# Causal attention layer followed by a Sinkhorn-routed two-expert feed-forward block

A Trainium2 kernel in Tile, and a series of changes to it. Each change is traced through the code, then its result is given.

The kernel walks `units` of attention work: TensorE computes scores, `row_max` finds row maxima up to `LEAD` = 44 steps ahead, and `attend` accumulates the weighted values in the single "ac" PSUM slot. Generators for projection, `finish`, `route` and `scatter` sit in `Lane` queues, and each attention step gives every lane a budget that it spends in first-in, first-out order. `route` picks two experts per token, and `scatter` writes one four-word entry per pair into the DRAM list `pairs`, which starts out filled with entries that point at spare rows of `results`. The expert phase reads its lists from `pairs`, gathers rows of `x1_rows` and runs the expert matmuls. Data dependencies and slot releases are tracked from the order in which the code issues accesses, except where `apart` declares that there is none.

## The inputs

The reference program's inputs, by name, type and shape:

~~~text
L0_attn_x: float32 [4, 1024, 256]
L0_attn_Wq_down: float32 [256, 1024]
L0_attn_Wk_down: float32 [256, 1024]
L0_attn_Wv_down: float32 [256, 1024]
L0_attn_Wq_up_c: float32 [64, 8]
L0_attn_Wq_up_e: float32 [64, 8]
L0_attn_Wk_up_c: float32 [64, 8]
L0_attn_Wk_up_e: float32 [64, 8]
L0_attn_Wv_up: float32 [64, 16]
L0_attn_Wc: float32 [256, 256]
L0_ffn_router_w: float32 [8, 256]
L0_ffn_router_b: float32 [8]
L0_ffn_temperature: float32 [1]
L0_ffn_wg: float32 [8, 256, 512]
L0_ffn_wp: float32 [8, 256, 512]
L0_ffn_wo: float32 [8, 512, 256]
~~~

## The kernel

This version passes the check below. Parts that the changes do not touch are left out, as marked.

~~~python
import math
from contextlib import ExitStack
import concourse.bass as bass
import concourse.tile as tile
from concourse import mybir
from concourse.masks import make_identity
from concourse._compat import with_exitstack
F32 = mybir.dt.float32
F32R = mybir.dt.float32r
BF16 = mybir.dt.bfloat16
I32 = mybir.dt.int32
AF = mybir.ActivationFunctionType
ALU = mybir.AluOpType
AX = mybir.AxisListType
N_MX, N_ST, N_BG = (3,2,2)
R_BUFS, X1_BUFS, PT_BUFS, SIDE = (1,2,3,0.035)
EO = 6
SIDE3 = 0.2
BUD3 = ((8,0,8,0),(4,4,8,8))
YB = 2
XG = 2
SCAT, SCAT3 = 2.0, 1.0
DZ = 3
HB = 6
SURE = 3
NMX = 1
NDV = 2
HOLE = (0,8)
PR = (200,0,0)
LEAD = 44
PSUM = bass.MemoryType.PSUM
DRAM = bass.MemoryType.DRAM
P = 128
EPS_LN = 1e-5
EPS_GATE = 1e-8
MASKED = -1e30
SINKHORN_ITERS = 3
# ... lines 38 to 54 left out
):
    nc = tc.nc
    B, T, C = x_in.shape
    DH = ups_in.shape[2] // 2
    DHE = DH // 2
    H = C // DH
    E, _, FF = wg_in.shape
    NB = T // P
    CC = C // P
    HG = 4
    NG = H // HG
    QC = 512
    NQC = T // QC
    BPQ = QC // P
    VW = DH + 1
    SLOT = 32
    NROW = 6 * DH
    NFC = FF // P
    scale = 1.0 / math.sqrt(DH)
    BT = B * T
    ER = 512
    SR = 256
    REGION = BT + SR
    NOVER = (2 * BT - 4 * ER + 2 * (SR - 1)) // SR
    NLIST = (E - 1) * REGION + 2 * ER + NOVER * SR
    NLIST += -NLIST % P
    const = ctx.enter_context(tc.tile_pool(name="const", bufs=1))
    sinkp = ctx.enter_context(tc.tile_pool(name="sinkp", bufs=2))
    small = ctx.enter_context(tc.tile_pool(name="small", bufs=4))
    ps_mx = ctx.enter_context(tc.tile_pool(name="ps_mx", bufs=N_MX, space=PSUM))
    ps_st = ctx.enter_context(tc.tile_pool(name="ps_st", bufs=N_ST, space=PSUM))
    ps_bg = ctx.enter_context(tc.tile_pool(name="ps_bg", bufs=N_BG, space=PSUM))
    ps_ac = ctx.enter_context(tc.tile_pool(name="ps_ac", bufs=1, space=PSUM))
    dram = ctx.enter_context(tc.tile_pool(name="dram", bufs=1, space=DRAM))
    work = ctx.enter_context(tc.tile_pool(name="work", bufs=1))
    actx = ctx.enter_context(ExitStack())
    attn = actx.enter_context(tc.tile_pool(name="attn", bufs=1, side="right"))
    exps = actx.enter_context(tc.tile_pool(name="exps", bufs=PT_BUFS, side="right"))
    pctx = ctx.enter_context(ExitStack())
    proj = pctx.enter_context(tc.tile_pool(name="proj", bufs=1))
    def mx_tile(name):
        return ps_mx.tile([P, QC], F32, tag="mx", name=name)
    def bg_tile(name):
        return ps_bg.tile([P, QC], F32, tag="bg", name=name)
    def st_tile(name):
        return ps_st.tile([P, QC], F32, tag="st", name=name)
    turn = [0]
    def any_tile(name):
        turn[0] += 1
        return (mx_tile, bg_tile, mx_tile, st_tile, bg_tile, mx_tile, st_tile)[turn[0] % 7](name)
    nc.scalar.preload_act_table_set("natural_log_exp_and_others")
    NST = 3
    qs = [attn.tile([P, NQC, HG, QC], BF16, name=f"qs{i}") for i in range(NST)]
    ks = [attn.tile([P, NQC, HG, QC], BF16, name=f"ks{i}") for i in range(NST)]
    va = [attn.tile([P, NB, H * VW + SLOT - VW], F32, name=f"va{i}") for i in range(2)]
# ... lines 110 to 112 left out
    ups = small.tile([P, 3, 2 * DH], F32, tag="up", name="ups", bufs=1)
# ... lines 114 to 116 left out
    def load_x(b, half):
        t = proj.tile([P, CC, QC], F32, tag="x_half", name=f"xh{b}_{half}")
        nc.sync.dma_start(
            out=t, in_=x_t[b, :, half * QC : (half + 1) * QC].rearrange("(c p) t -> p c t", p=P)
        )
        x_half[b, half] = t
    load_x(0, 0)
    nc.sync.dma_start(out=down[1], in_=downs[1])
    rope = proj.tile([P, 4, T], F32, name="rope")
# ... lines 126 to 129 left out
            nc.sync.dma_start(out=down[2], in_=downs[2])
    ident = const.tile([P, P], F32, name="ident")
    make_identity(nc, ident)
    ident_b = const.tile([P, P], BF16, name="ident_b")
    nc.vector.tensor_copy(ident_b, ident)
    mask = const.tile([P, P], BF16, name="mask")
    nc.gpsimd.memset(mask, 0.0)
    nc.gpsimd.affine_select(
        out=mask, in_=mask, pattern=[[-1, P]], compare_op=ALU.is_ge, fill=MASKED, base=0, channel_multiplier=1,
    )
    reach = const.tile([P, P], F32, name="reach")
    nc.gpsimd.memset(reach, -MASKED)
    nc.gpsimd.affine_select(
        out=reach, in_=reach, pattern=[[1, P]], compare_op=ALU.is_ge, fill=0.0, base=0, channel_multiplier=-1,
    )
    neg_half = const.tile([P, BPQ], F32, name="neg_half")
    nc.gpsimd.memset(neg_half, -0.5)
    for i in range(NST):
        nc.gpsimd.memset(ks[i][NROW : NROW + 2], 1.0)
    for t in va:
        nc.gpsimd.memset(t, 1.0)
    wqk_h = proj.tile([P, CC, 4 * P], F32R, name="wqk_h")
    wqk_l = proj.tile([P, CC, 4 * P], F32R, name="wqk_l")
    wv_h = proj.tile([P, CC, C], F32R, name="wv_h")
    wv_l = proj.tile([P, CC, C], F32R, name="wv_l")
    wc_sb = const.tile([P, CC, C], F32, name="wc_sb")
    rwT = const.tile([P, CC, E], F32, name="rwT")
    rb_sb = const.tile([P, E], F32, name="rb_sb")
    rtemp = const.tile([P, 1], F32, name="rtemp")
    def split(hi, lo, src, sub=None):
        nc.scalar.copy(hi, src)
        (sub or nc.vector).tensor_tensor(lo, src, hi.bitcast(F32), ALU.subtract)
    def mm3(ps, terms):
        n = len(terms)
        for i, (sh, sl, mh, ml) in enumerate(terms):
            nc.tensor.matmul(ps, lhsT=sh, rhs=mh, start=(i == 0), stop=False)
            nc.tensor.matmul(ps, lhsT=sh, rhs=ml, start=False, stop=False)
            nc.tensor.matmul(ps, lhsT=sl, rhs=mh, start=False, stop=(i == n - 1))
    for n in range(3):
        acc = any_tile(f"weffT{n}")
# ... lines 170 to 175 left out
        wT = proj.tile([P, QC], F32, tag="r", name=f"wT{n}", bufs=R_BUFS)
# ... lines 177 to 194 left out
    WAIT = -1.0
    attended = {}
    parts = {}
    def project(b, half, tile_):
        if half == 0:
            parts[b] = dram.tile([2, NQC, 3, DH, H, QC], BF16, name=f"parts{b}", tag="parts", bufs=2)
# ... lines 201 to 205 left out
        hi = proj.tile([P, CC, QC], F32R, tag="xT_h", name=f"xT_h{n}")
        lo = proj.tile([P, CC, QC], F32R, tag="xT_l", name=f"xT_l{n}")
# ... lines 208 to 212 left out
        def chunk(k):
            ps = tile_(f"qk_ps{n}_{k}")
            cut = slice(k * P, (k + 1) * P)
            mm3(ps, [(wqk_h[:, c, cut], wqk_l[:, c, cut], hi[:, c], lo[:, c]) for c in range(CC)])
            return ps
        def store(k, src, sub, rows):
            lv = proj.tile([P, 3, QC], BF16, tag=f"lv{k}", name=f"lv{n}_{k}")
            nc.scalar.copy(lv[:, 0], src)
            r = proj.tile([P, QC], F32, tag="r", name=f"r{n}_{k}", bufs=R_BUFS)
# ... lines 222 to 238 left out
        for o in range(2):
            t1 = proj.tile([P, QC], F32, tag="t1", name=f"t1_{n}_{o}", bufs=R_BUFS)
            nc.vector.tensor_tensor(t1, pair[o], rope[:, 2 * o, cols], ALU.mult)
            t2 = proj.tile([P, QC], F32, tag="t2", name=f"t2_{n}_{o}", bufs=R_BUFS)
# ... lines 243 to 266 left out
    def stack(unit, g):
        b, gs, qcs = unit
        i = units.index(unit) % NST
        def of(tiles, h, half):
            return tiles[i][:, gs.index(g) if qcs == (0,) else half, h]
        return (lambda h, half: of(qs, h, half)), (lambda h, half: of(ks, h, half))
    queued = [None]
    def load_stack(unit, halves=None):
        b, gs, qcs = unit
        i = units.index(unit) % NST
        for gi, g in enumerate(gs):
            heads = slice(g * HG, (g + 1) * HG)
            for c, qk_parts in enumerate(((0, 0), (0, 1), (0, 2), (1, 0), (1, 1), (2, 0))):
                for qk, tiles in enumerate((qs, ks)):
                    wanted = halves or (range(qcs[-1] + 1) if qk else qcs)
                    f0, f1 = wanted[0], wanted[-1] + 1
                    s0 = gi if qcs == (0,) else f0
                    rows = tiles[i][:NROW].rearrange("(d c) f h t -> d c f (h t)", c=6)
                    queued[0] = nc.sync.dma_start(
                        out=rows[:, c, s0 : s0 + f1 - f0],
                        in_=parts[b][qk, f0:f1, qk_parts[qk], :, heads].rearrange("f d h t -> d f (h t)"),
                    )
    def row_max(unit):
        b, gs, qcs = unit
        for g, half in [(g, qc) for g in gs for qc in qcs]:
            q, k = stack(unit, g)
            n = f"{b}_{g}_{half}"
            mx = work.tile([P, NQC, HG * BPQ], F32, tag="mx", name=f"mx{n}", bufs=2)
            mx_of = mx.rearrange("p f (h t) -> p f h t", t=BPQ)
            def scores(ps, h, t, kc, w, first, last):
                nc.tensor.matmul(
                    ps, lhsT=q(h, half)[:NROW, t * P : (t + 1) * P], rhs=k(h, kc)[:NROW, :w],
                    start=first, stop=last,
                )
            def diagonal_steps():
                for t in range(BPQ):
                    w = (t + 1) * P
                    m = QC // w
                    for h0 in range(0, HG, m):
                        ps = mx_tile(f"s{n}_{h0}_{t}")[:, : m * w]
                        each = ps.rearrange("p (h k) -> p h k", k=w)
                        for j in range(m):
                            scores(each[:, j], h0 + j, t, half, w, j == 0, False)
                            if j < m - 1:
                                yield
                        nc.tensor.matmul(
                            each[:, :, w - P :], lhsT=ident_b, rhs=mask.unsqueeze(1).to_broadcast([P, m, P]),
                            start=False, stop=True,
                        )
                        nc.vector.tensor_reduce(mx_of[:, half, h0 : h0 + m, t], each, AX.X, ALU.max)
                        yield
            diag = diagonal_steps()
            for h in range(HG):
                for t in range(BPQ):
                    for kc in range(half):
                        ps = mx_tile(f"s{n}_{h}_{t}_{kc}")
                        scores(ps, h, t, kc, QC, True, True)
                        nc.vector.tensor_reduce(mx_of[:, kc, h, t : t + 1], ps, AX.X, ALU.max)
                        yield
                    yield next(diag, None)
            for _ in diag:
                pass
            for j in range(1, half + 1):
                nc.vector.tensor_tensor(mx[:, 0], mx[:, 0], mx[:, j], ALU.max)
            R = HG * BPQ
            tp = mx_tile(f"mxT{n}")
            nc.tensor.transpose(tp[:R, :P], mx[:, 0], ident)
            nm = work.tile([R, 2, P], BF16, tag="nm", name=f"nm{n}", bufs=2)
            nc.scalar.activation(nm[:, 0], tp[:R, :P], AF.Copy, scale=-1.0)
            nc.vector.scalar_tensor_tensor(nm[:, 1], tp[:R, :P], -1.0, nm[:, 0], ALU.mult, ALU.subtract)
            i = units.index(unit) % NST
            at = gs.index(g) if qcs == (0,) else half
            for j in range(2):
                nc.scalar.dma_start(
                    out=qs[i][NROW + j : NROW + j + 1, at].rearrange("o h t -> o (h t)"), in_=nm[:, j]
                )
            yield 0
    yT = {}
    late_pool = [None]
    hole = [False]
    diagonal = [None]
    def in_turn(ins):
        if diagonal[0] is not None:
            tc.add_manual_dep(
                ins.ins, diagonal[0].ins.name,
                mybir.DependencyInfo(mybir.DependencyClass.NoSync, mybir.DependencyReason.SCHED_ONLY),
                reason="the attention goes first",
            )
    def attend(unit):
        b, gs, qcs = unit
        for g in gs:
            if qcs == (0,):
                y = late_pool[0].tile([P, QC], F32, name=f"yT{b}_{g}_0")
            else:
                y = work.tile([P, T], F32, tag=f"yT{g}", name=f"yT{b}_{g}", bufs=2 if g == 0 else 1)
# ... lines 362 to 365 left out
        def values(g, qc, kb, lo, pT):
            nkb = (qc + 1) * BPQ
            if kb == 0:
                acc[g, qc] = ps_ac.tile([P, QC], F32, tag="ac", name=f"y{b}_{g}_{qc}")
            for h in (HG - 1, *range(HG - 1)):
                at = (g * HG + h) * VW
                nc.tensor.matmul(
                    acc[g, qc][SLOT * h : SLOT * (h + 1), lo:], lhsT=va[b % 2][:, kb, at : at + SLOT],
                    rhs=pT[:, h, lo:], start=(kb == 0), stop=(kb == nkb - 1),
                )
            if kb == nkb - 1:
                nc.scalar.copy(yT[b, g, qc], acc[g, qc])
        for g, qc in [(g, qc) for g in gs for qc in qcs]:
            q, k = stack(unit, g)
            for kb in range((qc + 1) * BPQ):
                lo = max(0, kb * P - qc * QC)
                n = f"{b}_{g}_{qc}_{kb}"
                pT = exps.tile([P, HG, QC], F32, tag="pT", name=f"pT{n}")
# ... lines 384 to 418 left out
    pairs = dram.tile([NLIST, 4], I32, name="pairs")
    results = dram.tile([BT + ER, C], F32, name="results")
    x1_rows = dram.tile([BT, C], F32, name="x1_rows")
    rank = const.tile([P, E], F32, name="rank")
    base = const.tile([P, E], F32, name="base")
    floor = const.tile([P, E], F32, name="floor")
    for e in range(E):
        nc.gpsimd.memset(rank[:, e : e + 1], float(E - e))
        nc.gpsimd.memset(base[:, e : e + 1], float(e * REGION))
        nc.gpsimd.memset(floor[:, e : e + 1], float(e * REGION + ER))
    ones = const.tile([P, P], F32, name="ones")
    nc.gpsimd.memset(ones, 1.0)
    ones_b = const.tile([P, P], BF16, name="ones_b")
    nc.gpsimd.memset(ones_b, 1.0)
    before = const.tile([P, P], BF16, name="before")
    nc.gpsimd.memset(before, 1.0)
    nc.gpsimd.affine_select(
        out=before, in_=before, pattern=[[1, P]], compare_op=ALU.is_gt,
        fill=0.0, base=0, channel_multiplier=-1,
    )
    slot_i = const.tile([1, NOVER], I32, name="slot_i")
    nc.gpsimd.iota(slot_i, pattern=[[1, NOVER]], base=0, channel_multiplier=0)
    slot_no = const.tile([1, NOVER], F32, name="slot_no")
    nc.gpsimd.tensor_copy(slot_no, slot_i)
    def prepare():
        behind = ExitStack()
        behind.enter_context(tc.issue_after(queued[0].ins))
        nc.sync.dma_start(out=wc_sb, in_=wc_in.rearrange("(c p) m -> p c m", p=P))
        PER = NLIST // P
        none = exps.tile([P, HG * QC], F32, tag="pT", name="none")[:, :C]
        nc.vector.memset(none, 0)
        no_pair = exps.tile([P, HG * QC], F32, tag="pT", name="no_pair")
        no_pair = no_pair[:, : 4 * PER].bitcast(I32).rearrange("p (n w) -> p n w", w=4)
        nc.gpsimd.iota(no_pair[:, :, 3], pattern=[[1, PER]], base=0, channel_multiplier=PER)
        nc.vector.tensor_single_scalar(no_pair[:, :, 0], no_pair[:, :, 3], ER - 1, ALU.bitwise_and)
        nc.vector.tensor_single_scalar(no_pair[:, :, 1], no_pair[:, :, 0], BT, ALU.bitwise_or)
        nc.vector.memset(no_pair[:, :, 2:4], 0)
        nc.gpsimd.dma_start(out=pairs.rearrange("(p n) w -> p n w", p=P), in_=no_pair)
        nc.gpsimd.dma_start(
            out=results[BT:].rearrange("(n p) c -> p n c", p=P),
            in_=none.unsqueeze(1).to_broadcast([P, ER // P, C]),
        )
        nc.sync.dma_start(out=rwT, in_=router_w.rearrange("(c p) e -> p c e", p=P))
        nc.sync.dma_start(out=rb_sb, in_=router_b.partition_broadcast(P))
        nc.sync.dma_start(out=rtemp, in_=temperature.partition_broadcast(P))
        nc.vector.tensor_scalar_max(rtemp, rtemp, 0.1)
        nc.vector.reciprocal(rtemp, rtemp)
        behind.close()
        yield 0.2
    def layernorm(x, n):
        mv = small.tile([P, BPQ, 2], F32, tag="mv", name=f"mv_{n}", bufs=2)
        for i in range(BPQ):
            st = small.tile([P, 6], F32, tag="bnst", name=f"bnst_{n}_{i}")
            nc.vector.bn_stats(st, x[:, i, :])
            nc.vector.bn_aggr(mv[:, i, :], st)
        rstd = small.tile([P, BPQ], F32, tag="rstd", name=f"rstd_{n}", bufs=2)
# ... lines 475 to 481 left out
    def apart(what, kind, ins, others):
        seen = no_deps.setdefault(what, {})
        for o in others:
            for i in seen.get(o, ()):
                tc.declare_no_dep(ins.ins, i, reason="they touch rows of their own")
        seen.setdefault(kind, []).append(ins.ins)
    logits = {}
    def early_pool():
        return tc.tile_pool(name="early", bufs=1, reuse_waits="tile")
    def ffn_pool():
        return tc.tile_pool(name="ffn", bufs=1, side="right", reuse_waits="tile")
    def finish(b, halves=range(NQC), alone=False):
        if b not in logits:
            logits[b] = sinkp.tile([P, NB, E], F32, tag="lg", name=f"lg{b}")
        lg = logits[b]
        for half in halves:
            n = f"{b}_{half}"
            x1 = work.tile([P, BPQ, C], F32, tag="x1", name=f"x1_{n}", bufs=X1_BUFS)
# ... lines 500 to 503 left out
            yns, zTs, pos, xTs, rts = {}, {}, {}, {}, {}
            def own_tile(name):
                turn[0] += 1
                if alone and turn[0] % 3 == 0:
                    return ps_ac.tile([P, QC], F32, tag="ac", name=name)
                return bg_tile(name)
            def f_normal(i):
                tp = (any_tile if alone else bg_tile)(f"yt_ps{n}_{i}")
                for g in range(NG):
                    nc.tensor.transpose(
                        tp[:, g * P : (g + 1) * P], yT[b, g, half][:, i * P : (i + 1) * P], ident
                    )
                yv = tp.rearrange("p (h s) -> p h s", s=SLOT)
                rec = small.tile([P, H], F32, tag="rec", name=f"rec{n}_{i}")
                nc.vector.reciprocal(rec, yv[:, :, DH])
                yn = yns[i] = work.tile([P, H, DH], F32, tag="yn", name=f"yn{n}_{i}", bufs=YB)
                nc.vector.tensor_tensor(
                    yn, yv[:, :, :DH], rec.unsqueeze(2).to_broadcast([P, H, DH]), ALU.mult
                )
            def f_turn(i, src, of, name):
                if i % 2 == 0:
                    of[i // 2] = own_tile(f"{name}_ps{n}_{i}")
                tp = of[i // 2][:, i % 2 * C : (i % 2 + 1) * C]
                for c in range(CC):
                    nc.tensor.transpose(tp[:, c * P : (c + 1) * P], src[:, c * P : (c + 1) * P], ident)
                pool, bufs = (early, BPQ) if alone else (work, YB)
                zT = zTs[i] = pool.tile([P, CC, P], F32, tag="zT", name=f"{name}{n}_{i}", bufs=bufs)
                nc.scalar.copy(zT, tp.rearrange("p (c n) -> p c n", c=CC))
            def f_out(i):
                if i % 2 == 0:
                    pos[i // 2] = own_tile(f"po{n}_{i}")
                po = pos[i // 2][:, i % 2 * C : (i % 2 + 1) * C]
                for c in range(CC):
                    nc.tensor.matmul(
                        po, lhsT=zTs[i][:, c, :], rhs=wc_sb[:, c, :], start=(c == 0), stop=(c == CC - 1)
                    )
                nc.vector.tensor_tensor(x1[:, i, :], x1[:, i, :], po, ALU.add)
            def f_score(i):
                if not rts:
                    rts[0] = own_tile(f"rt{n}")
                for c in range(CC):
                    nc.tensor.matmul(
                        rts[0][:, i * E : (i + 1) * E], lhsT=zTs[i][:, c, :], rhs=rwT[:, c, :],
                        start=(c == 0), stop=(c == CC - 1),
                    )
# ... lines 549 to 586 left out
    def per_block(ap):
        return ap.unsqueeze(2).to_broadcast([P, NB, E])
    def per_expert(ap):
        return ap.unsqueeze(1).to_broadcast([P, NB, E])
    def route(b):
        lg = logits[b]
        def tiny(name):
            return sinkp.tile([P, NB], F32, tag=name, name=f"{name}{b}")
        def wide(name):
            return sinkp.tile([P, NB, E], F32, tag=name, name=f"{name}{b}")
        for it in range(SINKHORN_ITERS):
# ... lines 598 to 613 left out
            pm = sinkp.tile([P, E], F32, tag="sk_pm", name=f"sk_pm{b}_{it}")
# ... lines 615 to 623 left out
            es = sinkp.tile([P, E], F32, tag="sk_es", name=f"sk_es{b}_{it}")
# ... lines 625 to 627 left out
            nm = sinkp.tile([E, 1], F32, tag="sk_nm", name=f"sk_nm{b}_{it}")
            nc.vector.tensor_reduce(nm, tp[:E, :P], AX.X, ALU.max, negate=True)
            yield 0.0
            wt = sinkp.tile([E, P], F32, tag="sk_wt", name=f"sk_wt{b}_{it}")
            nc.scalar.activation(wt, tp[:E, :P], AF.Exp, bias=nm)
            dm = sinkp.tile([E, E], F32, tag="sk_dm", name=f"sk_dm{b}_{it}")
            nc.vector.tensor_scalar(dm, ident[:E, :E], nm, None, ALU.mult)
            yield 0.0
            ws = sinkp.tile([E, P], F32, tag="sk_ws", name=f"sk_ws{b}_{it}")
            ct = sinkp.tile([E, 1], F32, tag="sk_ct", name=f"sk_ct{b}_{it}")
# ... lines 638 to 642 left out
            cl = sinkp.tile([E, 1], F32, tag="sk_cl", name=f"sk_cl{b}_{it}")
            nc.scalar.activation(cl, ct, AF.Ln)
            yield 0.0
            dg = sinkp.tile([E, E], F32, tag="sk_dg", name=f"sk_dg{b}_{it}")
# ... lines 647 to 693 left out
        ent = sinkp.tile([P, NB, 2, 4], I32, tag="ent", name=f"ent{b}")
# ... lines 695 to 704 left out
        both = sinkp.tile([P, NB, E], BF16, tag="so_m", name=f"so_m{b}")
        nc.vector.tensor_tensor(both, picks[0], picks[1], ALU.add)
        yield 0.0
        sums = sinkp.tile([P, E], F32, tag="so_s", name=f"so_s{b}")
        nc.vector.tensor_reduce(sums, both.rearrange("p n e -> p e n"), AX.X, ALU.add)
        mf = both.rearrange("p n e -> p (n e)")
        NE = NB * E
        ps = bg_tile(f"so_ps{b}")
        nc.tensor.matmul(ps[:, :NE], lhsT=before, rhs=mf, start=True, stop=False)
        for n in range(1, NB):
            nc.tensor.matmul(
                ps[:, n * E : NE], lhsT=ones_b, rhs=mf[:, : NE - n * E], start=False, stop=(n == NB - 1)
            )
        nc.tensor.matmul(ps[:, NE : NE + E], lhsT=ones, rhs=sums, start=True, stop=True)
        pos = wide("so_p")
        nc.vector.tensor_tensor(
            pos, ps[:, :NE].rearrange("p (n e) -> p n e", e=E),
            base.unsqueeze(1).to_broadcast([P, NB, E]), ALU.add,
        )
        yield 0.0
        nc.vector.tensor_tensor(base, base, ps[:, NE : NE + E], ALU.add)
        if b == B - 2:
            nc.vector.tensor_tensor(base, base, floor, ALU.max)
        at = sinkp.tile([P, 2, NB], F32, tag="so_a", name=f"so_a{b}")
        for k in range(2):
            nc.vector.tensor_tensor(picks[k], picks[k], pos, ALU.mult)
        yield 0.0
        for k in range(2):
            nc.vector.tensor_reduce(at[:, k], picks[k], AX.X, ALU.add)
        yield 0.0
        ati = sinkp.tile([P, 2, NB], I32, tag="so_i", name=f"so_i{b}")
        nc.vector.tensor_copy(ati, at)
        yield 0.0
        places.add(f"S{b}", scatter(b, ent, ati))
    def scatter(b, ent, ati):
        for n in range(NB):
            for k in range(2):
                while not hole[0]:
                    yield WAIT
                ins = nc.gpsimd.indirect_dma_start(
                    out=pairs[:, :],
                    out_offset=bass.IndirectOffsetOnAxis(ap=ati[:, k, n : n + 1], axis=0),
                    in_=ent[:, n, k, :], in_offset=None,
                )
                in_turn(ins)
                apart("pairs", "last" if b == B - 1 else "write", ins, ("last", "write", "early"))
                yield SCAT3 if b == B - 2 else SCAT
    def tab(name, shape):
        return small.tile([1, *shape], F32, tag=name, name=name, bufs=1)
    shift = tab("shift", [E])
    for e in range(E):
        nc.gpsimd.memset(shift[:, e : e + 1], float(e * REGION + 2 * ER - SR + 1))
    tables = {}
    def lay_out():
        need = tab("need", [E])
        nc.vector.tensor_tensor(need, base[:1], shift, ALU.subtract)
        nc.vector.tensor_scalar_max(need, need, 0.0)
        needi = small.tile([1, E], I32, tag="needi", name="needi", bufs=1)
        nc.vector.tensor_copy(needi, need)
        nc.vector.tensor_single_scalar(needi, needi, int(math.log2(SR)), ALU.arith_shift_right)
        nc.vector.tensor_copy(need, needi)
        yield 0.0
        upto = need
        for n in (1, 2, 4):
            nxt = tab(f"upto{n}", [E])
            nc.vector.tensor_copy(nxt[:, :n], upto[:, :n])
            nc.vector.tensor_tensor(nxt[:, n:], upto[:, n:], upto[:, : E - n], ALU.add)
            upto = nxt
            yield 0.0
        hop = tab("hop", [E])
        nc.vector.tensor_scalar(hop, need, -float(SR), float(REGION), ALU.mult, ALU.add)
        yield 0.0
        past = tab("past", [NOVER, E - 1])
        nc.vector.tensor_tensor(
            past, slot_no.unsqueeze(2).to_broadcast([1, NOVER, E - 1]),
            upto[:, : E - 1].unsqueeze(1).to_broadcast([1, NOVER, E - 1]), ALU.is_ge,
        )
        yield 0.0
        table = tab("table", [2, NOVER])
        nc.vector.tensor_reduce(table[:, 0], past, AX.X, ALU.add)
        nc.vector.tensor_tensor(
            past, past, hop[:, : E - 1].unsqueeze(1).to_broadcast([1, NOVER, E - 1]), ALU.mult
        )
        yield 0.0
        nc.vector.tensor_reduce(table[:, 1], past, AX.X, ALU.add)
        nc.vector.scalar_tensor_tensor(table[:, 1], slot_no, float(SR), table[:, 1], ALU.mult, ALU.add)
        nc.vector.tensor_scalar(table[:, 1], table[:, 1], float(2 * ER), None, ALU.add)
        tables["slots"] = small.tile([1, 2, NOVER], I32, tag="ti", name="ti", bufs=1)
        nc.vector.tensor_copy(tables["slots"], table)
        tables["filled"] = small.tile([1, 1], I32, name="filled", bufs=1)
        nc.vector.tensor_copy(tables["filled"], upto[:, E - 1 :])
        yield 0.0
    def value(r, s, top):
        return nc.values_load(
            tables["slots"][0:1, r, s : s + 1], engines=[mybir.EngineType.SP], min_val=0, max_val=top,
            skip_runtime_bounds_check_because="worked out on the chip from counts that add up to 2 * B * T",
        )
    added = []
    def after(ins, other):
        tc.add_manual_dep(
            ins.ins, other.ins.name,
            mybir.DependencyInfo(mybir.DependencyClass.Sync, mybir.DependencyReason.DATA),
            reason="rows that both may touch",
        )
    class Slot:
        def __init__(self, which, s):
            self.which, self.s, self.name = which, s, f"{which}_{s}"
            self.rows = SR if which == 2 else ER
            self.blocks = self.rows // P
            self.raw, self.hl = [None] * 3, [None] * 3
            self.like = None
    lists = {}
    def pairs_of(k):
        if k.which == 2:
            row = value(1, k.s, NLIST - SR)
            k.ent = const.tile([P, k.blocks, 4], I32, name=f"ent_{k.name}")
# ... lines 821 to 824 left out
        if k.which not in lists:
            ent = lists[k.which] = const.tile([P, E, k.blocks, 4], I32, name=f"ents{k.which}")
# ... lines 827 to 834 left out
    def gather(k):
        k.xg = early.tile([P, ER // P, C], F32, tag="xg", name=f"xg{k.name}", bufs=XG)
        for j in range(k.blocks):
            ins = nc.gpsimd.indirect_dma_start(
                out=k.xg[:, j], out_offset=None, in_=x1_rows[: BT if k.which else BT - T],
                in_offset=bass.IndirectOffsetOnAxis(ap=k.ent[:, j, 0:1], axis=0),
            )
            if not k.which:
                in_turn(ins)
                apart("x1", "early", ins, ("last",))
    def weights(k, i):
        if k.like is not None:
            return
        if k.which == 2:
            if i == 0:
                k.e = value(0, k.s, E - 1)
            rows_e = bass.ds(k.e, 1)
        else:
            rows_e = slice(k.s, k.s + 1)
        w, n, f = ((wg_in, CC, FF), (wp_in, CC, FF), (wo_in, NFC, C))[i]
        t = k.raw[i] = early.tile([P, n, f], F32, tag=f"w{i}", name=f"w{i}_{k.name}")
        nc.sync.dma_start(out=t, in_=w[rows_e].rearrange("e (k p) f -> p (e k) f", p=P))
    def halves(k, i):
        if k.like is not None:
            k.hl[i] = k.like.hl[i]
            return
        w = k.raw[i]
        hi = ffn.tile(list(w.shape), F32R, tag=f"wh{i}", name=f"wh{i}_{k.name}", bufs=2)
        lo = ffn.tile(list(w.shape), F32R, tag=f"wl{i}", name=f"wl{i}_{k.name}", bufs=2)
        for n in range(w.shape[1] * w.shape[2] // QC):
            split(*(t.rearrange("p k f -> p (k f)")[:, n * QC : (n + 1) * QC] for t in (hi, lo, w)))
        k.hl[i] = hi, lo
    def rows(k, tile_):
        k.xh = early.tile([P, CC, ER], F32R, tag="xh", name=f"xh{k.name}", bufs=2)
        k.xl = early.tile([P, CC, ER], F32R, tag="xl", name=f"xl{k.name}", bufs=2)
        for c in range(CC):
            tp = tile_(f"xgT_ps{k.name}_{c}")
            for j in range(k.blocks):
                nc.tensor.transpose(tp[:, j * P : (j + 1) * P], k.xg[:, j, c * P : (c + 1) * P], ident)
            split(k.xh[:, c, : k.rows], k.xl[:, c, : k.rows], tp[:, : k.rows])
    def slot(k, between):
        R = k.rows
        hs = []
        for f in range(NFC):
# ... lines 879 to 886 left out
            r = early.tile([P, ER], F32, tag="relu", name=f"relu{k.name}_{f}", bufs=3)[:, :R]
            nc.scalar.activation(r, gate, AF.Relu)
            nc.vector.tensor_tensor(r, r, lin, ALU.mult)
            hh, hlo = (
                ffn.tile([P, ER], F32R, tag=i, name=f"{i}{k.name}_{f}", bufs=HB)[:, :R] for i in ("hh", "hl")
# ... lines 892 to 897 left out
        for j in range(k.blocks):
# ... lines 899 to 903 left out
            eo = early.tile([P, C], F32, tag="eo", name=f"eo{k.name}_{j}", bufs=EO)
# ... lines 905 to 919 left out
    def drain(gen):
        for _ in gen:
            pass
    class Lane:
        def __init__(self):
            self.todo, self.spent, self.budget = [], 0.0, 0.0
        def add(self, name, gen):
            self.todo.append((name, gen))
        def one(self):
            while self.todo:
                try:
                    c = next(self.todo[0][1])
                    return 0.0 if c is None else c
                except StopIteration:
                    self.todo.pop(0)
            return None
        def give(self, budget):
            self.budget += budget
            while self.todo and self.spent < self.budget:
                c = self.one()
                if c is None or c == WAIT:
                    self.spent = self.budget
                    break
                self.spent += max(c, 0.05)
            if not self.todo:
                self.spent = self.budget
        def until(self, name):
            while any(n == name for n, _ in self.todo):
                if self.one() is None:
                    break
    drain(project(0, 0, any_tile))
    load_stack(units[0], (0,))
    drain(project(0, 1, any_tile))
    load_stack(units[0], (1,))
    load_stack(units[1])
    maxima = (1 if step is None else step for u in units for step in row_max(u))
    early = project(1, 0, bg_tile)
    attended_to = maxed = 0
    for n in range(HG * BPQ + 1):
        maxed += next(maxima)
        if n % 3 == 2:
            next(early, None)
    lane, side, places = Lane(), Lane(), Lane()
    lane.add("P1", early)
    lane.add("P1", project(1, 1, bg_tile))
    lane.add("prepare", prepare())
    budget = {0: (8.0, 8.0, 8.0, 11.3), 1: (9.5, 9.5, 6.0, 11.3), 2: (9.5, 9.5, 6.0, 0.0)}
    first = [Slot(0, e) for e in range(E)]
    second = [Slot(1, e) for e in reversed(range(E))]
    second[0].like = first[-1]
    further = [Slot(2, n) for n in range(NOVER)]
    early = None
    def begin_early():
        pairs_of(first[0])
        for i in range(3):
            weights(first[0], i)
        gather(first[0])
    routed = [0]
    for i, unit in enumerate(units):
        b, gs, qcs = unit
        g = gs[0]
        last = b == B - 1
        if g == 0 and qcs[0] == 0 and b > 0:
            if b == 1:
                lane.until("P2h0")
            elif b == 2:
                lane.until("P3h0")
            lane.add(f"F{b - 1}", finish(b - 1))
            if b + 1 < B:
                lane.add(f"P{b + 1}", project(b + 1, 1, bg_tile))
            if last:
                lane.until(f"P{b}")
                pctx.close()
                late_pool[0] = pctx.enter_context(tc.tile_pool(name="late", bufs=1, reuse_waits="tile"))
        if g == 1 and 0 < b < B - 1 or g == 0 and last and qcs[0] == 1:
            lane.until(f"F{b - 1}")
        if g == 0 and last and qcs[0] == 1:
            lane.add("F", finish(b, (0,)))
        if g == 3 and b + 2 < B:
            lane.add(f"P{b + 2}h0", project(b + 2, 0, bg_tile))
        steps = len(gs) * sum(HG * BPQ * (qc + 1) for qc in qcs)
        give = BUD3[qcs[0]][g] if last else budget[b][g]
        for n, over in enumerate(attend(unit)):
            attended_to += not over
            if i + 2 < len(units):
                if units[i + 2][0] != units[i + 1][0]:
                    if n == 30:
                        lane.until(f"P{b + 1}")
                        load_stack(units[i + 2])
                elif n == 4:
                    load_stack(units[i + 2])
            while maxed < min(attended_to + LEAD, HG * BPQ + 3 * attended_to):
                with tc.high_priority(offset=PR[0]):
                    step = next(maxima, None)
                if step is None:
                    break
                maxed += step
            with tc.high_priority(offset=PR[1]):
                lane.give(give / steps)
            if routed[0] < b and not any(m == f"F{b - 1}" for m, _ in lane.todo):
                routed[0] = b
                side.add("R", route(b - 1))
            at = n - HG * BPQ * (len(qcs) - 1)
            hole[0] = qcs[-1] > 0 and HOLE[0] <= at < HOLE[1]
            with tc.high_priority(offset=PR[2]):
                side.give(SIDE3 if last else SIDE)
                places.give(1.0)
            if last and routed[0] == b and not side.todo and not places.todo and early is None:
                early = pctx.enter_context(early_pool())
                begin_early()
        if gs[-1] == NG - 1:
            attended[b] = True
    hole[0] = True
    side.until("R")
    places.until(f"S{B - 2}")
    lane.until("F")
    if early is None:
        early = pctx.enter_context(early_pool())
        begin_early()
    rows(first[0], bg_tile)
    actx.close()
    experts = ctx.enter_context(ExitStack())
    ffn = experts.enter_context(ffn_pool())
    for gen in (finish(B - 1, (1,), alone=True), route(B - 1), lay_out()):
        drain(gen)
        places.until(f"S{B - 1}")
    filled = nc.values_load(
        tables["filled"][0:1, 0:1], min_val=0, max_val=NOVER,
        skip_runtime_bounds_check_because="worked out on the chip from counts that add up to 2 * B * T",
    )
    def begin(keys, n, given):
        if n == len(keys):
            return
        k, nxt = keys[n], keys[n + 1] if n + 1 < len(keys) else None
        early_next = nxt is not None and (nxt.which == 0 or k.which > 0)
        if n not in given and (k.which and (n == 0 or not keys[n - 1].which)):
            pairs_of(k)
            gather(k)
        if early_next:
            pairs_of(nxt)
            gather(nxt)
        if n not in given:
            if n == 0:
                for i in range(3):
                    weights(k, i)
            rows(k, st_tile)
        for i in range(3):
            halves(k, i)
            if nxt is not None:
                weights(nxt, i)
            yield
    def run(keys, given=()):
        drain(begin(keys, 0, given))
        for n, key in enumerate(keys):
            slot(key, begin(keys, n + 1, given))
# ... lines 1075 to 1081 left out
    zp = ctx.enter_context(tc.tile_pool(name="zp", bufs=1))
    y_rows = out.rearrange("b t c -> (b t) c")
    zs = {}
    def rows_of(of, i, cut=slice(0, BPQ)):
        return of[i * QC : (i + 1) * QC].rearrange("(p n) c -> p n c", p=P)[:, cut]
    def load_z(i):
        z = zp.tile([P, CC, FF], F32, tag="z", name=f"z{i}", bufs=BT // QC)
        z = zs[i] = z.rearrange("p k f -> p (k f)").rearrange("p (n c) -> p n c", c=C)
        nc.sync.dma_start(out=z, in_=rows_of(results, i))
    def store_z(i, z, cut=slice(0, BPQ)):
        nc.sync.dma_start(out=rows_of(y_rows, i, cut), in_=z[:, cut])
# ... lines 1093 to 1096 left out
    for i in range(n_z):
        z = zs.pop(i)
        mv = small.tile([P, BPQ, 2], F32, tag="mv", name=f"mv_f{i}", bufs=2)
        for j in range(BPQ):
            st = small.tile([P, 6], F32, tag="bnst", name=f"bnst_f{i}_{j}")
            nc.vector.bn_stats(st, z[:, j, :])
            nc.vector.bn_aggr(mv[:, j, :], st)
        rstd = small.tile([P, BPQ], F32, tag="rstdz", name=f"rstd_f{i}", bufs=4)
        nc.gpsimd.tensor_scalar_add(rstd, mv[:, :, 1], EPS_LN / 4)
        nc.gpsimd.tensor_tensor(rstd, rstd, neg_half, ALU.pow)
        off = small.tile([P, BPQ], F32, tag="offz", name=f"off_f{i}", bufs=4)
# ... lines 1108 to 1124 left out
_OUTS = [((4, 1024, 256), 'float32')]
def _rope_tables(t, dim, heads):
    import numpy as np
    inv_freq = np.float32(1.0) / np.float32(10000.0) ** (np.arange(0, dim, 2, dtype=np.float32) / np.float32(dim))
    freqs = np.arange(t, dtype=np.float32)[:, None] * inv_freq.astype(np.float32)[None, :]
    emb = np.concatenate((freqs, freqs), axis=-1)
    cos, sin = np.cos(emb).astype(np.float32).T, np.sin(emb).astype(np.float32).T
    tables = (cos[0::2], -sin[0::2], cos[1::2], sin[1::2])
    return np.stack([np.tile(np.repeat(a, heads, axis=0), (2, 1)) for a in tables])
# ... lines 1134 to 1140 left out
    def parts(s):
        e = a[f'W{s}_up_e']
        return np.concatenate([a[f'W{s}_up_c'], e[:, 0::2], e[:, 1::2]], axis=1)
# ... lines 1144 to 1163 left out
def kernel(**inputs):
# ... lines 1165 to 1171 left out
    for name, a in _laid_out(inputs).items():
        arrays[f"in_{name}_dram"] = a
        args.append(nc.dram_tensor(f"in_{name}_dram", a.shape, _mybir.dt.from_np(a.dtype), kind="ExternalInput").ap())
    for i, (shape, dtype) in enumerate(_OUTS):
        dt = _mybir.dt.from_np(_np.dtype(dtype))
        args.append(nc.dram_tensor(f"out_{i}_dram", shape, dt, kind="ExternalOutput").ap())
# ... lines 1178 to 1183 left out
~~~

## The check

Each version is built for the chip and then run in the instruction-level simulator with its race detector on. The run must end, and the outputs must be finite and agree with the reference within bounds. A version can fail by a data race (a PSUM bank conflict among them), a semaphore race, a deadlock, NaN or inf, wrong values, a read of memory that it has not written, or a refusal by the build. The simulator fills memory that was never written with NaN and refuses most reads of bytes that still belong to an earlier tile. Tile gives a tile its slot at its first write; tiles of one tag take their slots in the order in which the code first writes them, while other ready work may be reordered; a deadlock over slots is found when the kernel is built.

## Change 1, to the kernel above

~~~diff
--- before.py
+++ after.py
@@ -1023,8 +1023,7 @@
             hole[0] = qcs[-1] > 0 and HOLE[0] <= at < HOLE[1]
             with tc.high_priority(offset=PR[2]):
                 side.give(SIDE3 if last else SIDE)
-                places.give(1.0)
-            if last and routed[0] == b and not side.todo and not places.todo and early is None:
+            if last and routed[0] == b and not side.todo and early is None:
                 early = pctx.enter_context(early_pool())
                 begin_early()
         if gs[-1] == NG - 1:
~~~

The change drops `places.give(1.0)` from the attention loop and removes `not places.todo` from the condition that opens `early`, so queued `scatter` generators advance only at the `places.until` calls. Two things are to be checked: whether every `scatter` that `pairs_of(first[0])` depends on is issued before it reads `pairs`, and whether `ent` and `ati` keep their two-deep `sinkp` slots until their `scatter` has read them.

`begin_early` calls `pairs_of(first[0])`, whose `lists` tile `[P, E, k.blocks, 4]` covers all experts. In the last batch `lane.until(f"F{b - 1}")` lets `route(B - 2)` join `side` by the first second-half unit. Each step then gives 0.2 and a `yield 0.0` costs 0.05: four yields a step, 512 over four units of 32 steps. `route` spans under 150 lines with `SINKHORN_ITERS` = 3, so it ends inside the loop, `side.todo` empties and `begin_early` runs. No line has advanced `places` by then: 3 × 16 scatters are first issued by `places.until(f"S{B - 2}")`, after the loop. The list read precedes them in the code, so it depends only on the fill from `no_pair`.

`ent` of `route(2)` needs the slot of `route(0)`. That slot is released after all its accessors, the late scatters included, and those need nothing from `route(2)`. The slots hold.

The entries read carry word 0 as index & 511 and word 1 as that | 4096. The first 512 pairs of every expert therefore gather unrelated rows and land in spare rows, and `k.which not in lists` being false from then on, that list is not read again. Those tokens lose expert output.

Verdict: it gives wrong values.

Result: the version gave wrong values.

~~~text
output 0 (4, 1024, 256): relative error 7.178e-01 (under 2e-2 is asked for); farthest at (2, 15, 138): 3.3180508613586426 for -2.434530735015869
~~~

## Change 2, to the kernel above

~~~diff
--- before.py
+++ after.py
@@ -1031,7 +1031,6 @@
             attended[b] = True
     hole[0] = True
     side.until("R")
-    places.until(f"S{B - 2}")
     lane.until("F")
     if early is None:
         early = pctx.enter_context(early_pool())
@@ -1042,7 +1041,6 @@
     ffn = experts.enter_context(ffn_pool())
     for gen in (finish(B - 1, (1,), alone=True), route(B - 1), lay_out()):
         drain(gen)
-        places.until(f"S{B - 1}")
     filled = nc.values_load(
         tables["filled"][0:1, 0:1], min_val=0, max_val=NOVER,
         skip_runtime_bounds_check_because="worked out on the chip from counts that add up to 2 * B * T",
~~~

The change removes both `places.until` calls after the attention loop, leaving `places.give(1.0)` inside the loop as the only call that advances `scatter`. Two things are to be checked: whether every scatter of `S{B - 2}` into `pairs` is issued before `begin_early` reads its list, and whether every scatter that `route(B - 1)` queues is issued before the remaining lists are read.

Inside the loop `begin_early` stands behind `not side.todo and not places.todo`, so a read made there follows the last scatter of `S{B - 2}`. The call after the loop, under `if early is None`, has no such line any more: `side.until("R")` advances only `side`, and entries still queued at that point are never written. That loss hangs on how far the lane got during attention; the next one does not.

`route(B - 1)` is drained after the loop, in `for gen in (finish(B - 1, (1,), alone=True), route(B - 1), lay_out())`. Its last act is `places.add(f"S{b}", scatter(b, ent, ati))`, which only stores a generator. `places.give(1.0)` sits in the attention loop, which has ended, and no other line takes a step of `places`. All 8 × 2 scatters of 128 pairs are missing: 2048 pairs, every one of the last batch.

`base` has counted them, so `lay_out` provides slots, but those list positions still hold `no_pair` entries, whose word 1 names rows from 4096 up. The slots laid out for the last batch write to spare rows, and its 1024 tokens come out without expert results.

Verdict: it gives wrong values.

Result: the version gave wrong values.

~~~text
output 0 (4, 1024, 256): relative error 6.224e-01 (under 2e-2 is asked for); farthest at (3, 641, 32): -2.146949291229248 for 2.676769971847534
~~~

## Change 3, to the kernel above

~~~diff
--- before.py
+++ after.py
@@ -735,12 +735,10 @@
         ati = sinkp.tile([P, 2, NB], I32, tag="so_i", name=f"so_i{b}")
         nc.vector.tensor_copy(ati, at)
         yield 0.0
-        places.add(f"S{b}", scatter(b, ent, ati))
-    def scatter(b, ent, ati):
         for n in range(NB):
+            while not hole[0]:
+                yield WAIT
             for k in range(2):
-                while not hole[0]:
-                    yield WAIT
                 ins = nc.gpsimd.indirect_dma_start(
                     out=pairs[:, :],
                     out_offset=bass.IndirectOffsetOnAxis(ap=ati[:, k, n : n + 1], axis=0),
@@ -748,7 +746,7 @@
                 )
                 in_turn(ins)
                 apart("pairs", "last" if b == B - 1 else "write", ins, ("last", "write", "early"))
-                yield SCAT3 if b == B - 2 else SCAT
+            yield SCAT3 if b == B - 2 else SCAT
     def tab(name, shape):
         return small.tile([1, *shape], F32, tag=name, name=name, bufs=1)
     shift = tab("shift", [E])
~~~

The change moves the body of `scatter` into `route`, so the indirect writes to `pairs` run in the `side` lane, with one wait and one cost per block. Two things are to be checked: whether each `route` issues its reads of `logits[b]` before a later "lg" tile needs that slot, and whether all scatters of earlier batches are issued before `pairs_of(first[0])` reads `pairs`.

`sinkp` has two slots per tag, so lg2 takes the slot of lg0 and lg3 that of lg1. The moved loop reads only `ent` and `ati`; the reads of `lg` stand before it. `side` is first-in, first-out, and a block's 2.0 takes 58 steps at 0.035, so `route(1)` starts late and can be issued after `finish(3, (0,))`. A slot is released only after every accessor of its tile, so the first write of lg3 waits for the reads of lg1 in `route(1)`. Those reads need lg1, tiles that `route(0)` has finished with, and a "bg" slot; `finish` keeps its score tile `rts[0]` meanwhile, one of `N_BG` = 2. Nothing in `route(1)` reads lg3, so no circle closes.

A route now leaves `side.todo` only after its eighth block. In the loop `not side.todo` therefore covers the scatters. After it, `hole[0] = True` ends every wait, and `side.until("R")` issues what is left of all three routes before `begin_early`. `route(B - 1)` is run to its end by `drain(gen)`, scatters included, before the later lists are read.

Verdict: it passes the check.

Result: the version passed the check.

## Change 4, on top of change 3

~~~diff
--- before.py
+++ after.py
@@ -13,13 +13,13 @@
 ALU = mybir.AluOpType
 AX = mybir.AxisListType
 N_MX, N_ST, N_BG = (3,2,2)
-R_BUFS, X1_BUFS, PT_BUFS, SIDE = (1,2,3,0.035)
+R_BUFS, X1_BUFS, PT_BUFS, SIDE, SCAT = (1,2,3,0.035,0.07)
 EO = 6
 SIDE3 = 0.2
 BUD3 = ((8,0,8,0),(4,4,8,8))
 YB = 2
 XG = 2
-SCAT, SCAT3 = 2.0, 1.0
+SCAT3 = 0.4
 DZ = 3
 HB = 6
 SURE = 3
@@ -130,12 +130,11 @@
             nc.sync.dma_start(out=down[2], in_=downs[2])
     ident = const.tile([P, P], F32, name="ident")
     make_identity(nc, ident)
-    ident_b = const.tile([P, P], BF16, name="ident_b")
-    nc.vector.tensor_copy(ident_b, ident)
-    mask = const.tile([P, P], BF16, name="mask")
+    mask = const.tile([P, QC], F32, name="mask")
     nc.gpsimd.memset(mask, 0.0)
     nc.gpsimd.affine_select(
-        out=mask, in_=mask, pattern=[[-1, P]], compare_op=ALU.is_ge, fill=MASKED, base=0, channel_multiplier=1,
+        out=mask[:, QC - P :], in_=mask[:, QC - P :], pattern=[[-1, P]], compare_op=ALU.is_ge,
+        fill=MASKED, base=0, channel_multiplier=1,
     )
     reach = const.tile([P, P], F32, name="reach")
     nc.gpsimd.memset(reach, -MASKED)
@@ -292,40 +291,26 @@
             q, k = stack(unit, g)
             n = f"{b}_{g}_{half}"
             mx = work.tile([P, NQC, HG * BPQ], F32, tag="mx", name=f"mx{n}", bufs=2)
-            mx_of = mx.rearrange("p f (h t) -> p f h t", t=BPQ)
-            def scores(ps, h, t, kc, w, first, last):
-                nc.tensor.matmul(
-                    ps, lhsT=q(h, half)[:NROW, t * P : (t + 1) * P], rhs=k(h, kc)[:NROW, :w],
-                    start=first, stop=last,
-                )
-            def diagonal_steps():
-                for t in range(BPQ):
-                    w = (t + 1) * P
-                    m = QC // w
-                    for h0 in range(0, HG, m):
-                        ps = mx_tile(f"s{n}_{h0}_{t}")[:, : m * w]
-                        each = ps.rearrange("p (h k) -> p h k", k=w)
-                        for j in range(m):
-                            scores(each[:, j], h0 + j, t, half, w, j == 0, False)
-                            if j < m - 1:
-                                yield
-                        nc.tensor.matmul(
-                            each[:, :, w - P :], lhsT=ident_b, rhs=mask.unsqueeze(1).to_broadcast([P, m, P]),
-                            start=False, stop=True,
-                        )
-                        nc.vector.tensor_reduce(mx_of[:, half, h0 : h0 + m, t], each, AX.X, ALU.max)
-                        yield
-            diag = diagonal_steps()
             for h in range(HG):
                 for t in range(BPQ):
-                    for kc in range(half):
-                        ps = mx_tile(f"s{n}_{h}_{t}_{kc}")
-                        scores(ps, h, t, kc, QC, True, True)
-                        nc.vector.tensor_reduce(mx_of[:, kc, h, t : t + 1], ps, AX.X, ALU.max)
+                    t0 = half * QC + t * P
+                    for k0 in range(0, t0 + P, QC):
+                        w = min(t0 + P - k0, QC)
+                        ps = mx_tile(f"s{n}_{h}_{t}_{k0}")
+                        nc.tensor.matmul(
+                            ps[:, :w], lhsT=q(h, half)[:NROW, t * P : (t + 1) * P], rhs=k(h, k0 // QC)[:NROW, :w],
+                            start=True, stop=True,
+                        )
+                        m = mx[:, k0 // QC, h * BPQ + t : h * BPQ + t + 1]
+                        if k0 < half * QC:
+                            nc.vector.tensor_reduce(m, ps, AX.X, ALU.max)
+                        else:
+                            dump = work.tile([P, QC], BF16, tag="dump", name=f"d{n}_{h}_{t}", bufs=2)
+                            nc.vector.tensor_tensor_reduce(
+                                out=dump[:, :w], in0=ps[:, :w], in1=mask[:, QC - w :],
+                                scale=1.0, scalar=MASKED, op0=ALU.add, op1=ALU.max, accum_out=m,
+                            )
                         yield
-                    yield next(diag, None)
-            for _ in diag:
-                pass
             for j in range(1, half + 1):
                 nc.vector.tensor_tensor(mx[:, 0], mx[:, 0], mx[:, j], ALU.max)
             R = HG * BPQ
@@ -445,8 +430,6 @@
         behind.enter_context(tc.issue_after(queued[0].ins))
         nc.sync.dma_start(out=wc_sb, in_=wc_in.rearrange("(c p) m -> p c m", p=P))
         PER = NLIST // P
-        none = exps.tile([P, HG * QC], F32, tag="pT", name="none")[:, :C]
-        nc.vector.memset(none, 0)
         no_pair = exps.tile([P, HG * QC], F32, tag="pT", name="no_pair")
         no_pair = no_pair[:, : 4 * PER].bitcast(I32).rearrange("p (n w) -> p n w", w=4)
         nc.gpsimd.iota(no_pair[:, :, 3], pattern=[[1, PER]], base=0, channel_multiplier=PER)
@@ -456,7 +439,7 @@
         nc.gpsimd.dma_start(out=pairs.rearrange("(p n) w -> p n w", p=P), in_=no_pair)
         nc.gpsimd.dma_start(
             out=results[BT:].rearrange("(n p) c -> p n c", p=P),
-            in_=none.unsqueeze(1).to_broadcast([P, ER // P, C]),
+            in_=mask[:, :C].unsqueeze(1).to_broadcast([P, ER // P, C]),
         )
         nc.sync.dma_start(out=rwT, in_=router_w.rearrange("(c p) e -> p c e", p=P))
         nc.sync.dma_start(out=rb_sb, in_=router_b.partition_broadcast(P))
@@ -957,7 +940,7 @@
         maxed += next(maxima)
         if n % 3 == 2:
             next(early, None)
-    lane, side, places = Lane(), Lane(), Lane()
+    lane, side = Lane(), Lane()
     lane.add("P1", early)
     lane.add("P1", project(1, 1, bg_tile))
     lane.add("prepare", prepare())
@@ -1021,15 +1004,13 @@
             hole[0] = qcs[-1] > 0 and HOLE[0] <= at < HOLE[1]
             with tc.high_priority(offset=PR[2]):
                 side.give(SIDE3 if last else SIDE)
-                places.give(1.0)
-            if last and routed[0] == b and not side.todo and not places.todo and early is None:
+            if last and routed[0] == b and not side.todo and early is None:
                 early = pctx.enter_context(early_pool())
                 begin_early()
         if gs[-1] == NG - 1:
             attended[b] = True
     hole[0] = True
     side.until("R")
-    places.until(f"S{B - 2}")
     lane.until("F")
     if early is None:
         early = pctx.enter_context(early_pool())
@@ -1040,7 +1021,6 @@
     ffn = experts.enter_context(ffn_pool())
     for gen in (finish(B - 1, (1,), alone=True), route(B - 1), lay_out()):
         drain(gen)
-        places.until(f"S{B - 1}")
     filled = nc.values_load(
         tables["filled"][0:1, 0:1], min_val=0, max_val=NOVER,
         skip_runtime_bounds_check_because="worked out on the chip from counts that add up to 2 * B * T",
~~~

The change computes diagonal row maxima with `tensor_tensor_reduce` against a wider F32 `mask`, takes the zero rows of `results` from `mask`, removes `places`, and re-paces the scatters. Two things are to be checked: whether `mask[:, QC - w :]` lines up with exactly the barred keys of every diagonal chunk, and whether `mask[:, :C]` holds only zeros when the DMA to `results[BT:]` reads it.

For block `t` of `half`, `t0` is half·512 + 128t. A chunk with `k0 < half * QC` lies wholly before the queries and takes the plain `tensor_reduce`. The other chunk has w = 128(t + 1), so w is 128, 256, 384 or 512, and its last 128 keys are the block's own. `mask[:, QC - w :]` always ends at column 512, where `affine_select` has put `MASKED` at column j > p of the last 128; its first w − 128 columns are zero. Exactly the later keys are barred, each row keeps at least key p, and `accum_out=m` fills the same place h·4 + t. Only `in0` is in PSUM, and the Trainium skill's page "PSUM — Partial Sum Buffer" allows VectorE one such tensor input.

The memset clears all 512 columns and the select rewrites only 384 to 511. `C` is 256, so `mask[:, :C]` is zero, no later line writes `mask`, and the DMA depends on the memset through the tile.

With scatters inside `route`, `places` was always empty. `not side.todo` and `side.until("R")` still put every scatter of the earlier batches before `begin_early`, whatever `SCAT` costs.

Verdict: it passes the check.

Result: the version passed the check.

## Change 5, on top of change 4

~~~diff
--- before.py
+++ after.py
@@ -13,13 +13,13 @@
 ALU = mybir.AluOpType
 AX = mybir.AxisListType
 N_MX, N_ST, N_BG = (3,2,2)
-R_BUFS, X1_BUFS, PT_BUFS, SIDE, SCAT = (1,2,3,0.035,0.07)
+R_BUFS, X1_BUFS, PT_BUFS, SIDE = (1,2,3,0.035)
 EO = 6
 SIDE3 = 0.2
 BUD3 = ((8,0,8,0),(4,4,8,8))
 YB = 2
 XG = 2
-SCAT3 = 0.4
+SCAT, SCAT3 = 2.0, 1.0
 DZ = 3
 HB = 6
 SURE = 3
@@ -430,6 +430,8 @@
         behind.enter_context(tc.issue_after(queued[0].ins))
         nc.sync.dma_start(out=wc_sb, in_=wc_in.rearrange("(c p) m -> p c m", p=P))
         PER = NLIST // P
+        none = exps.tile([P, HG * QC], F32, tag="pT", name="none")[:, :C]
+        nc.vector.memset(none, 0)
         no_pair = exps.tile([P, HG * QC], F32, tag="pT", name="no_pair")
         no_pair = no_pair[:, : 4 * PER].bitcast(I32).rearrange("p (n w) -> p n w", w=4)
         nc.gpsimd.iota(no_pair[:, :, 3], pattern=[[1, PER]], base=0, channel_multiplier=PER)
@@ -439,7 +441,7 @@
         nc.gpsimd.dma_start(out=pairs.rearrange("(p n) w -> p n w", p=P), in_=no_pair)
         nc.gpsimd.dma_start(
             out=results[BT:].rearrange("(n p) c -> p n c", p=P),
-            in_=mask[:, :C].unsqueeze(1).to_broadcast([P, ER // P, C]),
+            in_=none.unsqueeze(1).to_broadcast([P, ER // P, C]),
         )
         nc.sync.dma_start(out=rwT, in_=router_w.rearrange("(c p) e -> p c e", p=P))
         nc.sync.dma_start(out=rb_sb, in_=router_b.partition_broadcast(P))
@@ -718,10 +720,12 @@
         ati = sinkp.tile([P, 2, NB], I32, tag="so_i", name=f"so_i{b}")
         nc.vector.tensor_copy(ati, at)
         yield 0.0
+        places.add(f"S{b}", scatter(b, ent, ati))
+    def scatter(b, ent, ati):
         for n in range(NB):
-            while not hole[0]:
-                yield WAIT
             for k in range(2):
+                while not hole[0]:
+                    yield WAIT
                 ins = nc.gpsimd.indirect_dma_start(
                     out=pairs[:, :],
                     out_offset=bass.IndirectOffsetOnAxis(ap=ati[:, k, n : n + 1], axis=0),
@@ -729,7 +733,7 @@
                 )
                 in_turn(ins)
                 apart("pairs", "last" if b == B - 1 else "write", ins, ("last", "write", "early"))
-            yield SCAT3 if b == B - 2 else SCAT
+                yield SCAT3 if b == B - 2 else SCAT
     def tab(name, shape):
         return small.tile([1, *shape], F32, tag=name, name=name, bufs=1)
     shift = tab("shift", [E])
@@ -940,7 +944,7 @@
         maxed += next(maxima)
         if n % 3 == 2:
             next(early, None)
-    lane, side = Lane(), Lane()
+    lane, side, places = Lane(), Lane(), Lane()
     lane.add("P1", early)
     lane.add("P1", project(1, 1, bg_tile))
     lane.add("prepare", prepare())
@@ -1004,13 +1008,15 @@
             hole[0] = qcs[-1] > 0 and HOLE[0] <= at < HOLE[1]
             with tc.high_priority(offset=PR[2]):
                 side.give(SIDE3 if last else SIDE)
-            if last and routed[0] == b and not side.todo and early is None:
+                places.give(1.0)
+            if last and routed[0] == b and not side.todo and not places.todo and early is None:
                 early = pctx.enter_context(early_pool())
                 begin_early()
         if gs[-1] == NG - 1:
             attended[b] = True
     hole[0] = True
     side.until("R")
+    places.until(f"S{B - 2}")
     lane.until("F")
     if early is None:
         early = pctx.enter_context(early_pool())
@@ -1021,6 +1027,7 @@
     ffn = experts.enter_context(ffn_pool())
     for gen in (finish(B - 1, (1,), alone=True), route(B - 1), lay_out()):
         drain(gen)
+        places.until(f"S{B - 1}")
     filled = nc.values_load(
         tables["filled"][0:1, 0:1], min_val=0, max_val=NOVER,
         skip_runtime_bounds_check_because="worked out on the chip from counts that add up to 2 * B * T",
~~~

The change moves the indirect writes back into `scatter` on a `places` lane with its `until` calls, restores `SCAT, SCAT3 = 2.0, 1.0`, and zeroes `results[BT:]` from a `none` tile. Two things are to be checked: whether `ent` and `ati` keep their `sinkp` slots until `scatter` has read them, and whether every scatter that a list depends on is issued before `pairs_of` reads `pairs`.

`ent` and `ati` have two `sinkp` slots each, and `scatter` reads them after `route` has ended. `route(2)` needs the slots of batch 0. A slot is released after all accessors of its tile, the 16 indirect DMAs of S0 among them, so the new tile's first write waits for them. Those DMAs wait for their own `ent` and `ati`, the fill of `pairs` and, through `in_turn`, an attention instruction; none reads a later `ent`. The slots hold and no circle forms. For `route(3)`, S1 has already been issued by the `until` before it.

In the loop `begin_early` needs both `side.todo` and `places.todo` empty, hence S0 to S2 exhausted. After the loop `hole[0]` is true, `side.until("R")` ends the routes, and `places.until(f"S{B - 2}")` takes from the front of the queue, so all 48 scatters precede the read.

`route(B - 1)` queues S3, and the `until` right after its `drain` issues those 16 scatters before `lay_out` and the later lists. They start at or beyond `floor`, e·REGION + 512, outside the 512 entries of each first list. `none` is cleared over the `C` columns that its DMA reads.

Verdict: it passes the check.

Result: the version passed the check.

## Change 6, on top of change 4

~~~diff
--- before.py
+++ after.py
@@ -430,6 +430,8 @@
         behind.enter_context(tc.issue_after(queued[0].ins))
         nc.sync.dma_start(out=wc_sb, in_=wc_in.rearrange("(c p) m -> p c m", p=P))
         PER = NLIST // P
+        none = exps.tile([P, HG * QC], F32, tag="pT", name="none")[:, :C]
+        nc.vector.memset(none, 0)
         no_pair = exps.tile([P, HG * QC], F32, tag="pT", name="no_pair")
         no_pair = no_pair[:, : 4 * PER].bitcast(I32).rearrange("p (n w) -> p n w", w=4)
         nc.gpsimd.iota(no_pair[:, :, 3], pattern=[[1, PER]], base=0, channel_multiplier=PER)
@@ -439,7 +441,7 @@
         nc.gpsimd.dma_start(out=pairs.rearrange("(p n) w -> p n w", p=P), in_=no_pair)
         nc.gpsimd.dma_start(
             out=results[BT:].rearrange("(n p) c -> p n c", p=P),
-            in_=mask[:, :C].unsqueeze(1).to_broadcast([P, ER // P, C]),
+            in_=none.unsqueeze(1).to_broadcast([P, ER // P, C]),
         )
         nc.sync.dma_start(out=rwT, in_=router_w.rearrange("(c p) e -> p c e", p=P))
         nc.sync.dma_start(out=rb_sb, in_=router_b.partition_broadcast(P))
@@ -718,10 +720,12 @@
         ati = sinkp.tile([P, 2, NB], I32, tag="so_i", name=f"so_i{b}")
         nc.vector.tensor_copy(ati, at)
         yield 0.0
+        places.add(f"S{b}", scatter(b, ent, ati))
+    def scatter(b, ent, ati):
         for n in range(NB):
-            while not hole[0]:
-                yield WAIT
             for k in range(2):
+                while not hole[0]:
+                    yield WAIT
                 ins = nc.gpsimd.indirect_dma_start(
                     out=pairs[:, :],
                     out_offset=bass.IndirectOffsetOnAxis(ap=ati[:, k, n : n + 1], axis=0),
@@ -729,7 +733,7 @@
                 )
                 in_turn(ins)
                 apart("pairs", "last" if b == B - 1 else "write", ins, ("last", "write", "early"))
-            yield SCAT3 if b == B - 2 else SCAT
+                yield SCAT3 if b == B - 2 else SCAT
     def tab(name, shape):
         return small.tile([1, *shape], F32, tag=name, name=name, bufs=1)
     shift = tab("shift", [E])
@@ -940,7 +944,7 @@
         maxed += next(maxima)
         if n % 3 == 2:
             next(early, None)
-    lane, side = Lane(), Lane()
+    lane, side, places = Lane(), Lane(), Lane()
     lane.add("P1", early)
     lane.add("P1", project(1, 1, bg_tile))
     lane.add("prepare", prepare())
@@ -1004,7 +1008,8 @@
             hole[0] = qcs[-1] > 0 and HOLE[0] <= at < HOLE[1]
             with tc.high_priority(offset=PR[2]):
                 side.give(SIDE3 if last else SIDE)
-            if last and routed[0] == b and not side.todo and early is None:
+                places.give(1.0)
+            if last and routed[0] == b and not side.todo and not places.todo and early is None:
                 early = pctx.enter_context(early_pool())
                 begin_early()
         if gs[-1] == NG - 1:
~~~

The change moves the indirect writes into `scatter` on a `places` lane advanced by `places.give(1.0)` in the attention loop, and zeroes `results[BT:]` from a `none` tile. Two things are to be checked: whether every scatter of `S{B - 2}` is issued before `begin_early` reads `pairs`, and whether the scatters that `route(B - 1)` queues are issued before the later lists are read.

S2 has 16 scatters at `SCAT3` = 0.4, together 6.4. `places.give(1.0)` pays 8.0 over the eight steps of one window, and `SCAT` = 0.07 makes S0 and S1 cheaper still. `route(2)` joins `side` by the first second-half unit of the last batch and advances four yields a step, so the windows of the following units serve S2. `begin_early` in the loop also requires `not places.todo`. The first lists are read behind S2.

`route(B - 1)` now ends with `places.add(f"S{b}", scatter(b, ent, ati))` in place of the DMAs themselves. It is drained after the attention loop, and `drain` steps only the route; the scatter generator merely enters `places.todo`. The sole line that advances that lane is `places.give(1.0)`, inside the loop that is over. In the version it starts from, the same `drain` issued the writes.

So 8 blocks × 2 picks × 128 = 2048 entries are never written. `base` includes their counts, and `lay_out` plans slots over positions that still hold `no_pair`, with word 1 at 4096 or above. The slots planned for the last batch write to the spare rows, and all 1024 of its tokens miss their expert output.

Verdict: it gives wrong values.

Result: the version gave wrong values.

~~~text
output 0 (4, 1024, 256): relative error 5.090e-01 (under 2e-2 is asked for); farthest at (3, 641, 32): -2.146949291229248 for 2.676769971847534
~~~
